# A change to a kernel

A Trainium2 kernel in raw Bass. Each change is traced through the code before it is run; then its result is given, and at the end why.

## The inputs

From the reference program:

~~~python
kernel_name = 'mk_adaln_d2_jaxref_r8_f45a03'
~~~

The reference program's inputs, by name, type and shape:

~~~text
L0_attn_data: float32 [1, 2048, 512]
L0_attn_mask: int32 [512, 512]
L0_attn_weight: float32 [512, 512]
L0_attn_bias: float32 [512]
L0_ffn_gate_w: float32 [1376, 512]
L0_ffn_up_w: float32 [1376, 512]
L0_ffn_down_w: float32 [512, 1376]
L0_ffn_gate_a: float32 [16, 512]
L0_ffn_gate_b: float32 [1376, 16]
L0_ffn_up_a: float32 [16, 512]
L0_ffn_up_b: float32 [1376, 16]
L0_ffn_down_a: float32 [16, 1376]
L0_ffn_down_b: float32 [512, 16]
L0_c: float32 [1, 512]
L0_wmod: float32 [512, 3072]
L1_attn_W_in: float32 [2048, 512]
L1_attn_conv_w: float32 [1024, 4]
L1_attn_conv_b: float32 [1024]
L1_attn_W_x: float32 [64, 1024]
L1_attn_W_dt: float32 [1024, 32]
L1_attn_b_dt: float32 [1024]
L1_attn_A_log: float32 [1024, 16]
L1_attn_D: float32 [1024]
L1_attn_W_out: float32 [512, 1024]
L1_ffn_base_W: float32 [512, 512]
L1_ffn_router_W: float32 [8, 512]
L1_ffn_lora_A: float32 [8, 512, 16]
L1_ffn_lora_B: float32 [8, 16, 512]
L1_c: float32 [1, 512]
L1_wmod: float32 [512, 3072]
~~~

## The kernel

This version passes the check below. Parts that the changes do not touch are left out, as marked.

~~~python
from contextlib import ExitStack
from concourse import mybir
F32 = mybir.dt.float32
F16 = mybir.dt.float16
I32 = mybir.dt.int32
U32 = mybir.dt.uint32
ALU = mybir.AluOpType
ACT = mybir.ActivationFunctionType
X = mybir.AxisListType.X
P = 128
T = 2048
D = 512
# ... lines 13 to 17 left out
CH = 256
# ... lines 19 to 21 left out
KI = DI // P
NS = 16
RDT = 32
TAPS = 4
# ... lines 26 to 112 left out
def setup(nc, A, W, c, sb, ps, sems):
    SLOTS = 3
# ... lines 115 to 125 left out
    scale = sb("scale", [P, 2, KD], F32, c)
# ... lines 127 to 134 left out
    S = sems("cvec_loaded silu_c_done silu_cb_done wmod_0 wmod_1 wmod_used mod_step mod_done "
             "stage_0 stage_1 stage_2 stage_pre stage_hi stage_lo lora_loaded lora_zero lora_hi lora_split lora_mm blk_loaded bias_mm "
             "mask_sums mask_mm bias_loaded row_step", c)
# ... lines 138 to 140 left out
    def piece(kind, no, src, rows, high, low, parts, ln=None):
        width = high.shape[-1]
        cuts = []
        for k in range(parts):
            hi_k, lo_k = (high[:, k], low[:, k]) if len(high.shape) == 3 else (high, low)
            col = None if ln is None else scale[0:rows, ln, (k if parts > 1 else no):(k if parts > 1 else no) + 1]
# ... lines 147 to 149 left out
        pieces.append((kind, no, parts * width, rows, src, cuts))
# ... lines 151 to 170 left out
    before = {3: ((0, 0),), 4: ((0, 1),), 5: ((0, 3),), 6: ((0, 4),), 7: ((0, 2),), 8: ((0, 5),), 9: ((1, 0),), 11: ((1, 1),),
              13: ((1, 2),), 15: ((1, 3),), 16: ((1, 4),), 17: ((1, 5),)}
    mods = [m for n in range(N) for m in before.get(n, ())]
    mod_no = {m: i for i, m in enumerate(mods)}
    PRE = ("w0", "gate", "up", "down", "wout", "base", "lb")
    pre_no = {n: i + 1 for i, n in enumerate(n for n in range(N) if kinds[n] in PRE)}
    BIAS = ("win", "base", "ra")
    bias_no = {n: i + 1 for i, n in enumerate(n for n in range(N) if kinds[n] in BIAS)}
    loras = [n for n in range(N) if kinds[n] in ("gate", "up", "down")]
    lora_no = {n: i + 1 for i, n in enumerate(loras)}
# ... lines 181 to 184 left out
    def _(sp):
# ... lines 186 to 198 left out
        for n, (kind, _, cols, rows, src, _) in enumerate(pieces):
# ... lines 200 to 211 left out
            if len(src.shape) == 3:
                dst = dst.rearrange("p (k n) -> p k n", k=src.shape[1])
            sp.dma_start(dst, src).then_inc(stage_in[n % SLOTS], 16)
            if n == 0:
                load_lora(0)
            if n == 1:
                sp.dma_start(W["ident"][:], A["ident"]).then_inc(W["const_loaded"], 16)
                sp.dma_start(W["ga_bias"][:], A["bias"].to_broadcast([P, D])).then_inc(S["bias_loaded"], 16)
# ... lines 220 to 288 left out
    def _(act):
        def split_lora(r):
# ... lines 291 to 293 left out
            for j, w in enumerate(lora_widths[r]):
                nc.scalar.activation(lora_s[:, r % 2, j, 0:w], lora_f[:, j, 0:w], ACT.Copy, scale=WS).then_inc(S["lora_hi"], 1)
# ... lines 296 to 298 left out
        for n in range(1, N):
# ... lines 300 to 309 left out
            for a, b, high, low, col in cuts:
                src = stage[0:rows, n % SLOTS, a:b]
                if col is None:
                    op = nc.scalar.activation(high, src, ACT.Copy, scale=WS)
                else:
                    op = nc.scalar.activation(high, src, ACT.Identity, scale=col)
            op.then_inc(S["stage_hi"], 1)
    @block.vector
    def _(dve):
# ... lines 319 to 330 left out
        def diagonal(dst, src, tiles):
            stepped(nc.vector.tensor_tensor(picked[:, 0:tiles], src.rearrange("p (m q) -> p m q", q=P),
                                            W["ident"][:].unsqueeze(1).to_broadcast([P, tiles, P]), ALU.mult))
            return nc.vector.tensor_reduce(dst, picked[:, 0:tiles], X, ALU.add)
        def adaln(m):
# ... lines 336 to 339 left out
            src = ps_mod[:, i % 2]
            if q in (2, 5):
                dst = W["mod0"][:, q // 3, :] if l == 0 else gate1[:, q // 3, :]
                stepped(nc.vector.tensor_scalar(sgn[:], src, 0.0, 2.0, ALU.is_ge, ALU.mult))
                stepped(nc.vector.tensor_copy(dst, src))
# ... lines 345 to 349 left out
            dst = (W["shift0"], W["scale0"], shift, scale)[2 * l + q % 3][:, ln]
            if q % 3 == 0:
                op = diagonal(dst, src, KD)
# ... lines 353 to 355 left out
            else:
                stepped(diagonal(dst, src, KD))
                op = nc.vector.tensor_scalar(dst, dst, 1.0, WS if l else 1.0, ALU.add, ALU.mult)
# ... lines 359 to 377 left out
        def split_lora(r):
            dve.wait_ge(S["lora_hi"], 2 * (r + 1))
            for j, (at, w) in enumerate(zip((64, 32), lora_widths[r])):
# ... lines 381 to 391 left out
        for n in range(N):
# ... lines 393 to 406 left out
            if kind == "mask":
                nc.vector.tensor_reduce(msum[:], st.bitcast(I32).rearrange("p (b w) -> p b w", w=32), X, ALU.add)\
# ... lines 409 to 417 left out
            elif kind in ("gate", "up", "down"):
                dve.wait_ge(S["lora_mm"], lora_no[n])
                nc.vector.scalar_tensor_tensor(st, ps_lora[0:rows, 0:cols], 1.0 / (WS * WS), st, ALU.mult, ALU.add)\
# ... lines 421 to 436 left out
def products(pe, out, left, right, first=True, last=True):
    n = len(left)
    for k, ((lh, ll), (rh, rl)) in enumerate(zip(left, right)):
# ... lines 440 to 443 left out
def layer_0(nc, A, x2_dram, W, c, sb, ps, sems):
# ... lines 445 to 466 left out
    S = sems("x_loaded xb_done stats_done aggr_done veps_done rstd_done norm_done hT_done t_mm t_hi t_lo "
             "lin_mm o_used x1_done x1r_done gu_mm sil_done hid_done hid_hi hid_lo down_mm x2_done x2_stored met_dve met_pool", c)
# ... lines 469 to 547 left out
    def _(act):
        def high(e, ln, dst):
            for t in range(TT):
                act.wait_ge(S["t_mm"], e * TT + (t + 1))
                act.wait_ge(S["t_lo"], e * TT + (t + 1))
                for k in range(KD):
                    op = nc.scalar.activation(hT[:, t, k], ps_t[:, t, k], ACT.Identity, scale=W["scale0"][:, ln, k:k + 1],
                                              bias=W["shift0"][:, ln, k:k + 1])
# ... lines 556 to 559 left out
        def silu(k, m):
# ... lines 561 to 563 left out
            nc.scalar.activation(sil[0:rows, m % RING], ps_gu[0:rows, m % 4, 0], ACT.Silu, scale=1.0 / WS)\
# ... lines 565 to 586 left out
    def _(pool):
        pool.wait_ge(W["mhalf_set"], 3)
        pool.sem_inc(S["hid_lo"], HID_LAG)
        def add_bias(n, first):
# ... lines 591 to 593 left out
            nc.gpsimd.tensor_tensor(xb[:], xa[:], W["ga_bias"][:].unsqueeze(1).to_broadcast([P, TT, D]), ALU.add)\
              .then_inc(S["xb_done"], 1)
        def inv_std(e):
            pool.wait_ge(S["aggr_done"], e * TT + TT)
            nc.gpsimd.tensor_tensor(veps[:], mv[:, :, 1], W["epsilon"][:], ALU.add).then_inc(S["veps_done"], 1)
# ... lines 599 to 627 left out
    def _(dve):
# ... lines 629 to 631 left out
        def statistics(e, src):
            for t in range(TT):
                nc.vector.bn_stats(stats[:, t], src[:, t]).then_inc(S["stats_done"], 1)
# ... lines 635 to 638 left out
        def normalise(e, src):
            dve.wait_ge(S["rstd_done"], e + 1)
            for t in range(TT):
                nc.vector.tensor_scalar(xa[:, t], src[:, t], mv[:, t, 0:1], rstd[:, t:t + 1], ALU.subtract, ALU.mult)\
# ... lines 643 to 654 left out
        def add_linear(n, first):
            for t in range(TT):
# ... lines 657 to 664 left out
                nc.vector.tensor_tensor(x1[:, t], scaled[:], xb[:, t], ALU.add).then_inc(S["x1_done"], 1)
                dve.wait_ge(S["x1_done"], n * TT + (t + 1))
        def add_swiglu(k, t, last):
# ... lines 668 to 671 left out
            nc.vector.tensor_tensor(x1r[:, t], scaled[:], x1r[:, t], ALU.add).then_inc(S["x2_done"], 1)
# ... lines 673 to 705 left out
def layer_1(nc, A, x2_dram, bt_dram, out, W, c, sb, ps, sems):
    xa = sb("xn", [P, TT, D], F32, c)
    x3 = sb("x3", [P, TT, D], F32, c)
    zb = sb("zb", [P, 2, CH], F32, c)
    b_gh = sb("b_gh", [P, KI], F32, c)
    h3_h = sb("h3_h", [P, KD, CH], F16, c)
    h3_l = sb("h3_l", [P, KD, CH], F16, c)
    taps_raw = sb("taps_raw", [P, KI, TAPS + 1], F32, c)
    taps = sb("taps", [P, KI, TAPS + 1], F32, c)
    d_vec = sb("d_vec", [P, KI], F32, c)
    diag_t = sb("diag_t", [P, KI // 2, TAPS, P], F32, c)
    b_dt = sb("b_dt", [P, KI], F32, c)
    w_dt = sb("w_dt", [RDT, DI], F32, c)
    a_log = sb("a_log", [P, KI, NS], F32, c)
    a_neg = sb("a_neg", [P, KI, NS], F32, c)
    expert = sb("expert", [P, NE], F32, c)
    hist = sb("hist", [P, KI, TAPS - 1], F32, c)
    xw = sb("xw", [P, 2, TAPS - 1 + CH], F32, c)
    cv = sb("cv", [P, 2, CH], F32, c)
    th = sb("th", [P, 2, CH], F32, c)
    u = sb("u", [P, KI, CH], F32, c)
    u_h = sb("uu_h", [P, KI, CH], F16, c)
    u_l = sb("uu_l", [P, KI, CH], F16, c)
    h4_h = u_h[:, 0:KD]
    h4_l = u_h[:, KD:2 * KD]
    ssm = sb("ssm", [P, TT, RDT + 2 * NS], F32, c)
    ssn = sb("ssn", [P, TT, RDT + 2 * NS], F32, c)
    c_cur = sb("c_cur", [P, TT, NS], F32, c)
    msq = sb("msq", [P, TT, 3], F32, c)
    mse = sb("mse", [P, TT, 3], F32, c)
    rms = sb("rms", [P, TT, 3], F32, c)
    tsb = sb("tsb", [RDT + NS, CH], F32, c)
    b_all = sb("b_all", [P, NS, CH], F32, c)
    ab = sb("ab", [P, DG, CH], F32, c)
    dt = sb("dt", [P, KI, CH], F32, c)
    dtu = sb("dtu", [P, KI, CH], F32, c)
    sg = sb("sg", [P, KI, CH], F32, c)
    da = sb("da", [P, AHEAD, DG, 1 + CH], F32, c)
    dbu = sb("dbu", [P, AHEAD, DG, 1 + CH], F32, c)
    h = sb("h", [P, 2, DG, 1 + CH], F32, c)
    carry = sb("carry", [P, STEPS, DG], F32, c)
    acc = sb("acc", [P, TT, DI], F32, c)
    y32 = sb("y32", [P, 2, CH], F32, c)
    y_h = sb("y_h", [P, KI, CH], F16, c)
    y_l = sb("y_l", [P, KI, CH], F16, c)
    stats = sb("stats1", [P, TT, 6], F32, c)
    mv = sb("mv1", [P, TT, 2], F32, c)
    veps = sb("veps1", [P, TT], F32, c)
    rstd = sb("rstd1", [P, TT], F32, c)
    rl = sb("rl", [P, TT, RA], F32, c)
    top = sb("top", [P, TT, 8], F32, c)
    top_at = sb("top_at", [P, TT, 8], U32, c)
    at = sb("at", [P, TT, 2], F32, c)
    gap = sb("gap", [P, TT], F32, c)
    e2 = sb("e2", [P, TT], F32, c)
    e2p = sb("e2p", [P, TT], F32, c)
    inv = sb("inv", [P, TT], F32, c)
    w12 = sb("w12", [P, TT, 2], F32, c)
    wd = sb("wd", [P, 2, TT, NE], F32, c)
    mid = y32[:, 0].rearrange("p (t w) -> p t w", w=ER)
    mid_h = sb("mid_h", [P, TT, P], F16, c)
    mid_l = sb("mid_l", [P, TT, P], F16, c)
    ps_h = ps("ps_h", [P, 2, TT, D], c)
    ps_m = ps("ps_m", [P, 2, D], c)
    ps_s = ps("ps_s", [P, D], c)
    ps_o = ps("ps_o1", [P, D], c)
    S = sems("w1_loaded taps_done diag_done aexp_done aneg_done zeros_done bgh_done "
             "xa_loaded x3_loaded stats_a aggr_a veps_a rstd_a norm_a "
             "stats_b aggr_b veps_b rstd_b norm_b "
             "t3_mm t3_hi t3_lo gate_mm gate_th gate_sg x_mm xw_done conv_pe conv_dve conv_step tanh_done u_done u_hi u_lo wx_mm "
             "ssm_done sq_done ms_done me_done rms_done ssn_done tsb_mm tsb_done bt_stored b_0 b_1 b_2 b_3 "
             "du_done dt_mm dt_abs dt_exp dt_ln dt_done dtu_done c_done "
             "exp_done dbu_done scan_done carry_done hT_done hT_used "
             "y_mm y_done y_hi y_lo wo_mm x3_done t4_mm t4_hi t4_lo ra_mm rl_done "
             "top_done top_at_done at_done gap_done e2_done e2p_done inv_done w1_done w2_done m1_done m2_done wd_done "
             "mid_done mid_mm mid_hi mid_lo base_mm out_done out_stored met_dve met_pe met_pool", c)
    b_in = (S["b_0"], S["b_1"], S["b_2"], S["b_3"])
    BQ = NS // 4
    LASTC = NCH - 1
    x2_v = x2_dram.rearrange("(c t p) d -> c p t d", p=P, t=TT)
    out_v = out.rearrange("a (c t p) d -> c p (a t) d", p=P, t=TT)
    USES = STEPS + NDG
    def use_of_step(s):
        return s + 1 + (s >= UB_AT)
    def use_of_init(g):
        return g * (UB_AT + 1)
    def scans_before(i, s):
        return i * STEPS + (s - AHEAD + 1)
    block = c.enter_context(nc.Block())
    @block.sync
    def _(sp):
        sp.dma_start(taps_raw[:], A["conv"]).then_inc(S["w1_loaded"], 16)
        sp.dma_start(d_vec[:], A["D"]).then_inc(S["w1_loaded"], 16)
        sp.dma_start(b_dt[:], A["b_dt"]).then_inc(S["w1_loaded"], 16)
        sp.dma_start(w_dt[:], A["W_dt"]).then_inc(S["w1_loaded"], 16)
        sp.dma_start(a_log[:], A["A_log"]).then_inc(S["w1_loaded"], 16)
        sp.dma_start(expert[:], A["expert"]).then_inc(S["w1_loaded"], 16)
        def load_xa(n):
            sp.dma_start(xa[:], x2_v[n]).then_inc(S["xa_loaded"], 16)
        def spread_b(n, first):
            sp.wait_ge(S["tsb_done"], n + 1)
            sp.dma_start(bt_dram[n].rearrange("a (s t) -> (a s) t", s=NS), tsb[RDT:RDT + NS, :]).then_inc(S["bt_stored"], 16)
            sp.wait_ge(S["bt_stored"], n * 16 + 16)
            for q in range(4):
                if not first:
                    sp.wait_ge(S["dbu_done"], (n - 1) * STEPS + (NS + BQ * q + BQ))
                sp.dma_start(b_all[:, BQ * q:BQ * q + BQ, :],
                             bt_dram[n][:, BQ * q * CH:(BQ * q + BQ) * CH].to_broadcast([P, BQ * CH])
                             .rearrange("p (s t) -> p s t", s=BQ)).then_inc(b_in[q], 16)
        def iteration(i, p, n, first, second):
            if n is not None:
                if first or second:
                    sp.wait_ge(S["t3_mm"], n * TT)
                else:
                    sp.wait_ge(S["t4_mm"], p * TT)
                load_xa(n)
            if p is not None:
                if not second:
                    sp.wait_ge(S["out_stored"], p * 16)
                sp.dma_start(x3[:], x2_v[p]).then_inc(S["x3_loaded"], 16)
            if n is not None:
                spread_b(n, False)
            if p is not None:
                store(p)
        def store(p):
            sp.wait_ge(S["out_done"], value(p, TT, 1))
            sp.dma_start(out_v[p], x3[:]).then_inc(S["out_stored"], 16)
        load_xa(0)
        spread_b(0, True)
        iteration(0, None, 1, True, False)
        iteration(1, 0, 2, False, True)
        with sp.Fori(2, LASTC) as i:
            iteration(i, i - 1, i + 1, False, False)
        iteration(LASTC, LASTC - 1, None, False, False)
        sp.wait_ge(S["out_stored"], LASTC * 16)
        sp.dma_start(x3[:], x2_v[LASTC]).then_inc(S["x3_loaded"], 16)
        store(LASTC)
        sp.wait_ge(S["out_stored"], NCH * 16)
    def at_slot(table, s, lag=1):
        return table.get(s - lag, ())
    @block.tensor
    def _(pe):
        last_s = [None]
        def take_s(sem, val):
            if last_s[0] is not None:
                pe.wait_ge(*last_s[0])
            last_s[0] = (sem, val)
# ... lines 853 to 864 left out
        def x_tile(n, m, first):
# ... lines 866 to 868 left out
            else:
                pe.wait_ge(S["xw_done"], n * (3 * KI) + 3 * (m - 1))
# ... lines 871 to 875 left out
        def gate_tile(n, m):
            if m == 0:
                pe.wait_ge(S["ssm_done"], n + 1)
            elif m == 1:
                pe.wait_ge(S["xw_done"], n * (3 * KI) + 3 * KI)
# ... lines 881 to 900 left out
        def wx(n):
            pe.wait_ge(S["xw_done"], n * (3 * KI) + 3 * (KI - 1))
# ... lines 903 to 915 left out
        def convolve(n, m):
            if m % 2:
                return
            take_s(S["tanh_done"], value(n, KI, m))
            pe.wait_ge(S["xw_done"], n * (3 * KI) + (3 * m + 2))
            for tap in range(TAPS):
                mm = pe.matmul(ps_s[:, 0:CH], diag_t[:, m // 2, tap], xw[:, m % 2, tap:tap + CH], start=(tap == 0),
                               stop=(tap == TAPS - 1))
            mm.then_inc(S["conv_pe"], 1)
# ... lines 925 to 994 left out
        def iteration(i, p, n, first, second):
            for s in range(STEPS):
# ... lines 997 to 1008 left out
                if n is not None:
                    for t in T3_AT.get(s, ()):
                        turn_in_a(n, t)
                    for m in at_slot(XT_AT, s):
                        convolve(n, m)
# ... lines 1014 to 1037 left out
                        for m in GA_AT.get(s, ()):
                            gate_tile(n, m)
                if p is not None and s == MID_AT:
                    turn_mid(p)
                if p is not None:
                    for q in BASE_AT.get(s, ()):
                        experts(p, q)
        pe.wait_ge(S["diag_done"], KI // 2 * TAPS)
        pe.wait_ge(S["w1_loaded"], 16 * 6)
        for t in range(TT):
            turn_in_a(0, t)
        for m in range(KI):
            x_tile(0, m, True)
            if m:
                convolve(0, m - 1)
        convolve(0, KI - 1)
        wx(0)
        turn_tsb(0)
        gate_tile(0, 0)
        gate_tile(0, 1)
        for m in range(DG):
            dt_tile(0, m)
        gate_tile(0, 2)
        gate_tile(0, 3)
        iteration(0, None, 1, True, False)
        iteration(1, 0, 2, False, True)
        with pe.Fori(2, LASTC) as i:
            last_s[0] = (S["mid_lo"], i - 1)
            iteration(i, i - 1, i + 1, False, False)
        last_s[0] = (S["mid_lo"], LASTC - 1)
        iteration(LASTC, LASTC - 1, None, False, False)
        for m in range(DG, KI):
            turn_y(LASTC, m)
        for q in range(4 * TT):
            out_projection(LASTC, q, False)
        for t in range(TT):
            turn_in_b(LASTC, t)
        pe.wait_ge(S["t4_lo"], NCH * TT)
        router(LASTC)
        turn_mid(LASTC)
        for q in range(2 * TT):
            experts(LASTC, q)
    @block.scalar
    def _(act):
        def exps(i, s, first):
            g, st = s // NS, s % NS
            if not (first and s < AHEAD):
                act.wait_ge(S["scan_done"], scans_before(i, s))
            if not first:
                act.wait_ge(S["carry_done"], (i - 1) * STEPS + (s + 1))
            nc.scalar.activation(dbu[:, s % AHEAD, :, 0], carry[:, s, :], ACT.Copy)
            if st == 0:
                act.wait_ge(S["dt_done"], i * 2 + (g + 1))
            for j in range(DG):
                m = g * DG + j
                ex = nc.scalar.activation(da[:, s % AHEAD, j, 1:], dt[:, m], ACT.Exp, scale=a_neg[:, m, st:st + 1])
            ex.then_inc(S["exp_done"], 1)
        def high(n, t, mm, hi, dst, src):
            act.wait_ge(mm, n * TT + (t + 1))
            nc.scalar.activation(dst[:, :, t * P:(t + 1) * P], src[:].rearrange("p (k q) -> p k q", k=KD), ACT.Copy)\
              .then_inc(hi, 1)
        def x_in(n, m, first):
            act.wait_ge(S["x_mm"], value(n, KI, m))
            if not (first and m < 2):
                act.wait_ge(S["conv_dve"] if m % 2 else S["conv_pe"], n * (KI // 2) + (m // 2))
            nc.scalar.activation(xw[:, m % 2, 0:TAPS - 1], hist[:, m], ACT.Copy).then_inc(S["xw_done"], 1)
            bias = W["b_in"][:, m:m + 1]
            nc.scalar.activation(xw[:, m % 2, TAPS - 1:], ps_m[:, m % 2, 0:CH], ACT.Identity, scale=1.0 / WS, bias=bias)\
              .then_inc(S["xw_done"], 1)
            act.wait_ge(S["xw_done"], n * (3 * KI) + (3 * m + 1))
            nc.scalar.activation(hist[:, m], ps_m[:, m % 2, CH - TAPS + 1:CH], ACT.Identity, scale=1.0 / WS, bias=bias)\
              .then_inc(S["xw_done"], 1)
        def x_tanh(n, m, first):
            act.wait_ge(S["conv_dve"] if m % 2 else S["conv_pe"], n * (KI // 2) + (m // 2 + 1))
            if not (first and m < 2):
                act.wait_ge(S["u_done"], n * KI + (m - 1))
            if not first and m < 2:
                act.wait_ge(S["gate_sg"], n * KI + (m - 1))
            bias = taps[:, m, TAPS:TAPS + 1]
            if m % 2:
                nc.scalar.activation(th[:, m % 2], cv[:, m % 2], ACT.Tanh).then_inc(S["tanh_done"], 1)
                return
            nc.scalar.activation(cv[:, m % 2], ps_s[:, 0:CH], ACT.Identity, bias=bias)
            nc.scalar.activation(th[:, m % 2], ps_s[:, 0:CH], ACT.Tanh, bias=bias).then_inc(S["tanh_done"], 1)
        def u_high(n, m):
            act.wait_ge(S["u_done"], value(n, KI, m))
            nc.scalar.activation(u_h[:, m], u[:, m], ACT.Copy).then_inc(S["u_hi"], 1)
        def gate_tanh(i, m, first=False):
            act.wait_ge(S["gate_mm"], value(i, KI, m))
            if m < 2:
                act.wait_ge(S["u_done"], i * KI + (KI - 1 + m))
            if not (first and m < 2):
                act.wait_ge(S["gate_sg"], i * KI + (m - 1))
            nc.scalar.activation(th[:, m % 2], ps_m[:, m % 2, 0:CH], ACT.Tanh, scale=0.5 / WS, bias=b_gh[:, m:m + 1])
            nc.scalar.activation(zb[:, m % 2], ps_m[:, m % 2, 0:CH], ACT.Identity, scale=1.0 / WS,
                                 bias=W["b_in"][:, KI + m:KI + m + 1]).then_inc(S["gate_th"], 1)
        def dt_abs(n, m, first=False):
            act.wait_ge(S["dt_mm"], value(n, KI, m))
            if m == DG:
                act.wait_ge(S["hT_done"], n * USES + 1)
            if m == 0 and not first:
                act.wait_ge(S["hT_done"], (n - 1) * USES + (use_of_init(1) + 1))
            nc.scalar.activation(dt[:, m], ps_m[:, m % 2, 0:CH], ACT.Identity, bias=b_dt[:, m:m + 1])
            nc.scalar.activation(ab[:, m % DG], ps_m[:, m % 2, 0:CH], ACT.Abs, bias=b_dt[:, m:m + 1]).then_inc(S["dt_abs"], 1)
        def dt_log(n, g):
            act.wait_ge(S["dt_abs"], n * KI + (g + 1) * DG)
            nc.scalar.activation(ab[:], ab[:], ACT.Exp, scale=-1.0).then_inc(S["dt_exp"], 1)
            act.wait_ge(S["dt_exp"], n * 2 + (g + 1))
            nc.scalar.activation(ab[:], ab[:], ACT.Ln, bias=1.0).then_inc(S["dt_ln"], 1)
        def d_u(n, g):
            act.wait_ge(S["dt_done"], n * 2 + (g + 1))
            if g == 0:
                act.wait_ge(S["u_done"], n * KI + KI)
            for j in range(DG):
                m = g * DG + j
                op = nc.scalar.activation(ab[:, j], u[:, m], ACT.Copy, scale=d_vec[:, m:m + 1])
            op.then_inc(S["du_done"], 1)
        def ssm_in(n):
            act.wait_ge(S["wx_mm"], n + 1)
            nc.scalar.activation(ssm[:].rearrange("p t w -> p (t w)"), ps_m[:, 0, 0:TT * 64], ACT.Copy, scale=1.0 / WS)\
              .then_inc(S["ssm_done"], 1)
        def tsb_in(n):
            act.wait_ge(S["tsb_mm"], n + 1)
            nc.scalar.activation(tsb[:], ps_s[0:RDT + NS, 0:CH], ACT.Copy).then_inc(S["tsb_done"], 1)
        def y_high(i, m):
            act.wait_ge(S["y_done"], value(i, KI, m))
            nc.scalar.activation(y_h[:, m], y32[:, m % 2], ACT.Copy).then_inc(S["y_hi"], 1)
        def router_in(p):
            act.wait_ge(S["ra_mm"], p + 1)
            nc.scalar.activation(rl[:].rearrange("p t w -> p (t w)"), ps_o[:, 0:TT * RA], ACT.Copy, scale=1.0 / WS)\
              .then_inc(S["rl_done"], 1)
        def router_exp(p):
            act.wait_ge(S["gap_done"], p + 1)
            nc.scalar.activation(e2[:], gap[:], ACT.Exp).then_inc(S["e2_done"], 1)
        def mid_high(p):
            act.wait_ge(S["mid_mm"], p + 1)
            nc.scalar.activation(mid_h[:].rearrange("p t w -> p (t w)"), ps_s[:, 0:TT * P], ACT.Copy).then_inc(S["mid_hi"], 1)
        def others(i, p, n, first, s):
            for m in at_slot(DTB_AT, s, 2):
                dt_abs(i, m)
            if s == 4:
                dt_log(i, 1)
            if s == 6:
# ... lines 1181 to 1262 left out
    def _(pool):
# ... lines 1264 to 1273 left out
        def inv_std(n, aggr, ve, rs):
            pool.wait_ge(aggr, n * TT + TT)
            nc.gpsimd.tensor_tensor(veps[:], mv[:, :, 1], W["epsilon"][:], ALU.add).then_inc(ve, 1)
# ... lines 1277 to 1311 left out
        def iteration(i, p, n, first):
            for s in range(STEPS):
                db(i, s, first)
                if s:
                    others(i, p, n, first, s - 1)
            others(i, p, n, first, STEPS - 1)
        inv_std(0, S["aggr_a"], S["veps_a"], S["rstd_a"])
        for m in range(KI):
            u_low(0, m)
        rms_pow(0)
        dt_u(0, 0)
        iteration(0, None, 1, True)
        iteration(1, 0, 2, False)
        with pool.Fori(2, LASTC) as i:
            iteration(i, i - 1, i + 1, False)
        iteration(LASTC, LASTC - 1, None, False)
        for m in range(DG, KI):
            y_low(LASTC, m)
        inv_std(LASTC, S["aggr_b"], S["veps_b"], S["rstd_b"])
    @block.vector
    def _(dve):
        def scans(i, s, first):
            dve.wait_ge(S["exp_done"], value(i, STEPS, s))
            dve.wait_ge(S["dbu_done"], value(i, STEPS, s))
            if not (first and s < 2):
                dve.wait_ge(S["carry_done"], i * STEPS + (s - 1))
            hs, das, dbs = (x.rearrange("p j t -> p (j t)") for x in (h[:, s % 2], da[:, s % AHEAD], dbu[:, s % AHEAD]))
            nc.vector.tensor_tensor_scan(hs, das, dbs, 0.0, ALU.mult, ALU.add)\
              .then_inc(S["scan_done"], 1)
        def add_state(i, s):
            g, st, use = s // NS, s % NS, use_of_step(s)
            dve.wait_ge(S["hT_done"], value(i, USES, use))
            dve.wait_ge(S["hT_used"], i * USES + use)
            for t in range(TT):
                part = acc[:, t, g * DG * P:(g + 1) * DG * P]
                op = nc.vector.scalar_tensor_tensor(part, ps_h[:, use % 2, t], c_cur[:, t, st:st + 1], part,
                                                    ALU.mult, ALU.add)
            op.then_inc(S["hT_used"], 1)
        def keep_state(i, s):
            dve.wait_ge(S["scan_done"], value(i, STEPS, s))
            nc.vector.tensor_copy(carry[:, s, :], h[:, s % 2, :, CH]).then_inc(S["carry_done"], 1)
        def start_acc(i, g, first):
            use = use_of_init(g)
            dve.wait_ge(S["hT_done"], value(i, USES, use))
            if not first:
                dve.wait_ge(S["y_mm"], (i - 1) * KI + (g + 1) * DG)
            for t in range(TT):
                cp = nc.vector.tensor_copy(acc[:, t, g * DG * P:(g + 1) * DG * P], ps_h[:, use % 2, t])
            cp.then_inc(S["hT_used"], 1)
        def keep_c(i, first):
            if not first:
                dve.wait_ge(S["hT_used"], i * USES)
            nc.vector.tensor_copy(c_cur[:], ssn[:, :, RDT + NS:]).then_inc(S["c_done"], 1)
            dve.wait_ge(S["c_done"], i + 1)
        def statistics(n, src, st, ag):
            for t in range(TT):
                nc.vector.bn_stats(stats[:, t], src[:, t]).then_inc(st, 1)
            for t in range(TT):
                dve.wait_ge(st, n * TT + (t + 1))
                dve.sem_inc(S["met_dve"], 1)
                nc.vector.bn_aggr(mv[:, t], stats[:, t]).then_inc(ag, 1)
        def normalise(n, src, rs, norm):
            dve.wait_ge(rs, n + 1)
            for t in range(TT):
                nc.vector.tensor_scalar(xa[:, t], src[:, t], mv[:, t, 0:1], rstd[:, t:t + 1], ALU.subtract, ALU.mult)\
                  .then_inc(norm, 1)
        def low(n, t, hi, lo, src, dst, bank):
            dve.wait_ge(hi, n * TT + (t + 1))
            tok = slice(t * P, (t + 1) * P)
            nc.vector.tensor_tensor(dst[:, :, tok], bank[:].rearrange("p (k q) -> p k q", k=KD), src[:, :, tok],
                                    ALU.subtract).then_inc(lo, 1)
        def convolve(n, m, first):
            if m % 2 == 0:
                return
            dve.wait_ge(S["xw_done"], n * (3 * KI) + (3 * m + 2))
            if not (first and m < 2):
                dve.wait_ge(S["u_done"], n * KI + (m - 1))
            for a, tap in enumerate(range(TAPS - 1, -1, -1)):
                w = taps[:, m, tap:tap + 1]
                src = xw[:, m % 2, tap:tap + CH]
                if a == 0:
                    op = nc.vector.tensor_scalar(cv[:, m % 2], src, w, taps[:, m, TAPS:TAPS + 1], ALU.mult, ALU.add)
                else:
                    dve.wait_ge(S["conv_step"], n * (3 * (KI // 2)) + (3 * (m // 2) + a))
                    op = nc.vector.scalar_tensor_tensor(cv[:, m % 2], src, w, cv[:, m % 2], ALU.mult, ALU.add)
                op.then_inc(S["conv_dve"] if a == TAPS - 1 else S["conv_step"], 1)
        def make_u(n, m):
            dve.wait_ge(S["tanh_done"], value(n, KI, m))
            nc.vector.scalar_tensor_tensor(u[:, m], th[:, m % 2], 1.0, cv[:, m % 2], ALU.add, ALU.mult).then_inc(S["u_done"], 1)
        def make_sg(i, m, first=False):
            dve.wait_ge(S["gate_th"], value(i, KI, m))
            if not first:
                dve.wait_ge(S["y_done"], (i - 1) * KI + (m + 1))
            nc.vector.scalar_tensor_tensor(sg[:, m], th[:, m % 2], 1.0, zb[:, m % 2], ALU.add, ALU.mult).then_inc(S["gate_sg"], 1)
        def dt_add(n, g):
            dve.wait_ge(S["dt_ln"], n * 2 + (g + 1))
            grp = slice(g * DG, (g + 1) * DG)
            nc.vector.scalar_tensor_tensor(dt[:, grp], dt[:, grp], 0.0, ab[:], ALU.max, ALU.add).then_inc(S["dt_done"], 1)
        def mean_squares(n):
            dve.wait_ge(S["ssm_done"], n + 1)
            nc.vector.tensor_tensor(ssn[:], ssm[:], ssm[:], ALU.mult).then_inc(S["sq_done"], 1)
            dve.wait_ge(S["sq_done"], n + 1)
            nc.vector.tensor_reduce(msq[:, :, 0:1], ssn[:, :, 0:RDT].unsqueeze(2), X, ALU.add).then_inc(S["ms_done"], 1)
            nc.vector.tensor_reduce(msq[:, :, 1:3], ssn[:, :, RDT:].rearrange("p t (b s) -> p t b s", b=2), X, ALU.add)\
              .then_inc(S["ms_done"], 1)
            dve.wait_ge(S["ms_done"], n * 2 + 2)
            nc.vector.tensor_scalar(mse[:, :, 0:1], msq[:, :, 0:1], 1.0 / RDT, RMS_EPS, ALU.mult, ALU.add).then_inc(S["me_done"], 1)
            nc.vector.tensor_scalar(mse[:, :, 1:3], msq[:, :, 1:3], 1.0 / NS, RMS_EPS, ALU.mult, ALU.add).then_inc(S["me_done"], 1)
        def rms_apply(n):
            dve.wait_ge(S["rms_done"], n + 1)
            nc.vector.tensor_tensor(ssn[:, :, 0:RDT], ssm[:, :, 0:RDT], rms[:, :, 0:1].to_broadcast([P, TT, RDT]), ALU.mult)\
              .then_inc(S["ssn_done"], 1)
            nc.vector.tensor_tensor(ssn[:, :, RDT:].rearrange("p t (b s) -> p t b s", b=2),
                                    ssm[:, :, RDT:].rearrange("p t (b s) -> p t b s", b=2),
                                    rms[:, :, 1:3].unsqueeze(3).to_broadcast([P, TT, 2, NS]), ALU.mult).then_inc(S["ssn_done"], 1)
        def make_y(i, m, first):
            dve.wait_ge(S["y_mm"], value(i, KI, m))
            if not (first and m < 2):
                dve.wait_ge(S["y_lo"], i * KI + (m - 1))
            nc.vector.scalar_tensor_tensor(y32[:, m % 2], ps_s[:, 0:CH], 0.5, sg[:, m], ALU.mult, ALU.mult)\
              .then_inc(S["y_done"], 1)
        def add_out_projection(p, t):
            dve.wait_ge(S["wo_mm"], value(p, TT, t))
            dve.wait_ge(S["x3_loaded"], p * 16 + 16)
            nc.vector.scalar_tensor_tensor(x3[:, t], ps_o[:], 1.0 / WS, x3[:, t], ALU.mult, ALU.add).then_inc(S["x3_done"], 1)
        def choose(p):
            dve.wait_ge(S["rl_done"], p + 1)
            dve.sem_inc(S["met_dve"], 1)
            for t in range(TT):
                nc.vector.max(top[:, t], rl[:, t, 0:NE]).then_inc(S["top_done"], 1)
            for t in range(TT):
                dve.wait_ge(S["top_done"], p * TT + (t + 1))
                dve.sem_inc(S["met_dve"], 1)
                nc.vector.max_index(top_at[:, t], top[:, t], rl[:, t, 0:NE]).then_inc(S["top_at_done"], 1)
            nc.vector.tensor_tensor(gap[:], top[:, :, 1], top[:, :, 0], ALU.subtract).then_inc(S["gap_done"], 1)
            dve.wait_ge(S["top_at_done"], p * TT + TT)
            nc.vector.tensor_copy(at[:], top_at[:, :, 0:2]).then_inc(S["at_done"], 1)
        def weigh(p):
            dve.wait_ge(S["e2_done"], p + 1)
            nc.vector.tensor_scalar(e2p[:], e2[:], 1.0, None, ALU.add).then_inc(S["e2p_done"], 1)
            dve.wait_ge(S["e2p_done"], p + 1)
            nc.vector.reciprocal(inv[:], e2p[:]).then_inc(S["inv_done"], 1)
            dve.wait_ge(S["inv_done"], p + 1)
            nc.vector.tensor_scalar(w12[:, :, 0], inv[:], 2.0, None, ALU.mult).then_inc(S["w1_done"], 1)
            dve.wait_ge(S["w1_done"], p + 1)
            nc.vector.tensor_tensor(w12[:, :, 1], w12[:, :, 0], e2[:], ALU.mult).then_inc(S["w2_done"], 1)
            dve.wait_ge(S["w2_done"], p + 1)
            dve.wait_ge(S["at_done"], p + 1)
            for t in range(TT):
                for b in range(2):
                    nc.vector.tensor_scalar(wd[:, b, t], expert[:], at[:, t, b:b + 1], w12[:, t, b:b + 1],
                                            ALU.is_equal, ALU.mult).then_inc(S["m1_done"], 1)
            dve.wait_ge(S["m1_done"], p * (2 * TT) + 2 * TT)
            nc.vector.tensor_tensor(wd[:, 0], wd[:, 0], wd[:, 1], ALU.add).then_inc(S["wd_done"], 1)
            dve.wait_ge(S["wd_done"], p + 1)
            nc.vector.tensor_tensor(mid.rearrange("p t (e r) -> p t e r", e=NE),
                                    rl[:, :, NE:].rearrange("p t (e r) -> p t e r", e=NE),
                                    wd[:, 0].unsqueeze(3).to_broadcast([P, TT, NE, LORA]), ALU.mult).then_inc(S["mid_done"], 1)
        def mid_low(p):
            dve.wait_ge(S["mid_hi"], p + 1)
            nc.vector.tensor_tensor(mid_l[:].rearrange("p t w -> p (t w)"), ps_s[:, 0:TT * P],
                                    mid_h[:].rearrange("p t w -> p (t w)"), ALU.subtract).then_inc(S["mid_lo"], 1)
        def add_experts(p, t):
            dve.wait_ge(S["base_mm"], value(p, TT, t))
            nc.vector.scalar_tensor_tensor(x3[:, t], ps_o[:], 1.0 / WS, x3[:, t], ALU.mult, ALU.add).then_inc(S["out_done"], 1)
        def iteration(i, p, n, first, second):
            for s in range(STEPS):
                scans(i, s, first)
                if s == 0 and not first:
                    add_state(i - 1, STEPS - 1)
                if s == 0:
                    keep_c(i, first)
                if s == 1:
                    start_acc(i, 0, first)
                if s == UB_AT + 1:
                    start_acc(i, 1, first)
                if s:
                    add_state(i, s - 1)
                keep_state(i, s)
                if s == 3:
                    dt_add(i, 1)
                if p is not None:
                    for m in at_slot(YB_AT, s):
                        make_y(p, m, False)
                if n is not None and s == 1:
                    dve.wait_ge(S["xa_loaded"], n * 16 + 16)
                    statistics(n, xa, S["stats_a"], S["aggr_a"])
                if n is not None and s == 2:
                    normalise(n, xa, S["rstd_a"], S["norm_a"])
                for m in at_slot(GB_AT, s, 2):
                    make_sg(i, m, first)
                if n is not None:
                    for t in at_slot(T3_AT, s):
                        low(n, t, S["t3_hi"], S["t3_lo"], h3_h, h3_l, ps_s)
                    for m in at_slot(XT_AT, s, 4):
                        make_u(n, m)
                    for m in at_slot(XT_AT, s, 2):
                        convolve(n, m, False)
                if p is not None and s == 8:
                    add_out_projection(p, 0)
                if p is not None and s == 16:
                    add_out_projection(p, 1)
                if p is not None and s == 17:
                    dve.wait_ge(S["x3_done"], p * TT + TT)
                    statistics(p, x3, S["stats_b"], S["aggr_b"])
                if p is not None and s == 18:
                    normalise(p, x3, S["rstd_b"], S["norm_b"])
                for m in at_slot(YA_AT, s):
                    make_y(i, m, first)
                if n is not None:
                    for m in at_slot(GA_AT, s, 2):
                        make_sg(n, m)
                if n is not None and s == WX_AT + 2:
                    mean_squares(n)
                if n is not None and s == WX_AT + 3:
                    rms_apply(n)
                if p is not None:
                    for t in at_slot(T4_AT, s):
                        low(p, t, S["t4_hi"], S["t4_lo"], h4_h, h4_l, ps_o)
                if p is not None and s == RA_AT + 1:
                    choose(p)
                if p is not None and s == RA_AT + 2:
                    weigh(p)
                if n is not None and s == 29:
                    dt_add(n, 0)
                if p is not None and s == MID_AT + 1:
                    mid_low(p)
                if p is not None:
                    for q in at_slot(BASE_AT, s):
                        if q % 2:
                            add_experts(p, q // 2)
        nc.vector.memset(da[:, :, :, 0], 0.0).then_inc(S["zeros_done"], 1)
        nc.vector.memset(hist[:], 0.0).then_inc(S["zeros_done"], 1)
        nc.vector.memset(carry[:], 0.0).then_inc(S["zeros_done"], 1)
        dve.wait_ge(S["w1_loaded"], 16 * 6)
        nc.vector.tensor_scalar(taps[:], taps_raw[:], 0.5, None, ALU.mult).then_inc(S["taps_done"], 1)
        dve.wait_ge(S["taps_done"], 1)
        for m in range(0, KI, 2):
            for tap in range(TAPS):
                nc.vector.tensor_scalar(diag_t[:, m // 2, tap], W["ident"][:], taps[:, m, tap:tap + 1], None, ALU.mult)\
                  .then_inc(S["diag_done"], 1)
        nc.vector.tensor_scalar(b_gh[:], W["b_in"][:, KI:], 0.5, None, ALU.mult).then_inc(S["bgh_done"], 1)
        dve.wait_ge(S["aexp_done"], 1)
        nc.vector.tensor_scalar(a_neg[:], a_neg[:], -1.0, None, ALU.mult).then_inc(S["aneg_done"], 1)
        dve.wait_ge(S["taps_done"], 1)
        dve.wait_ge(S["zeros_done"], 3)
        dve.wait_ge(S["xa_loaded"], 16)
        statistics(0, xa, S["stats_a"], S["aggr_a"])
        normalise(0, xa, S["rstd_a"], S["norm_a"])
        for t in range(TT):
            low(0, t, S["t3_hi"], S["t3_lo"], h3_h, h3_l, ps_s)
        for m in range(KI):
            convolve(0, m, True)
            make_u(0, m)
        mean_squares(0)
        rms_apply(0)
        make_sg(0, 0, True)
        make_sg(0, 1, True)
        dt_add(0, 0)
        make_sg(0, 2, True)
        make_sg(0, 3, True)
        iteration(0, None, 1, True, False)
        iteration(1, 0, 2, False, True)
        with dve.Fori(2, LASTC) as i:
            iteration(i, i - 1, i + 1, False, False)
        iteration(LASTC, LASTC - 1, None, False, False)
        add_state(LASTC, STEPS - 1)
        for m in range(DG, KI):
            make_y(LASTC, m, False)
        for t in range(TT):
            add_out_projection(LASTC, t)
        dve.wait_ge(S["x3_done"], NCH * TT)
        statistics(LASTC, x3, S["stats_b"], S["aggr_b"])
        normalise(LASTC, x3, S["rstd_b"], S["norm_b"])
        for t in range(TT):
            low(LASTC, t, S["t4_hi"], S["t4_lo"], h4_h, h4_l, ps_o)
        choose(LASTC)
        weigh(LASTC)
        mid_low(LASTC)
        for t in range(TT):
            add_experts(LASTC, t)
def kernel(**inputs):
    import numpy as np
    import concourse.bacc as bacc
    from concourse.bass_utils import run_bass_kernel_spmd
    I = {k: np.asarray(v) for k, v in inputs.items()}
    arrays = {
        "x": I["L0_attn_data"].reshape(T, D),
        "mask": I["L0_attn_mask"].T, "w0": I["L0_attn_weight"].T, "bias": I["L0_attn_bias"].reshape(1, D),
        "gate_w": I["L0_ffn_gate_w"].T, "up_w": I["L0_ffn_up_w"].T, "down_w": I["L0_ffn_down_w"].T,
        "gate_a": I["L0_ffn_gate_a"], "gate_b": I["L0_ffn_gate_b"].T,
        "up_a": I["L0_ffn_up_a"], "up_b": I["L0_ffn_up_b"].T,
        "down_a": I["L0_ffn_down_a"], "down_b": I["L0_ffn_down_b"].T,
        "c": np.stack([I["L0_c"].reshape(KD, P), I["L1_c"].reshape(KD, P)]).transpose(2, 0, 1),
        "wmod0": I["L0_wmod"], "wmod1": I["L1_wmod"],
        "W_in": I["L1_attn_W_in"].T,
        "conv": np.concatenate([I["L1_attn_conv_w"], I["L1_attn_conv_b"].reshape(DI, 1)], axis=1)
        .reshape(KI, P, TAPS + 1).transpose(1, 0, 2),
        "W_x": I["L1_attn_W_x"].T, "W_dt": I["L1_attn_W_dt"].T,
        "b_dt": I["L1_attn_b_dt"].reshape(KI, P).T,
        "A_log": I["L1_attn_A_log"].reshape(KI, P, NS).transpose(1, 0, 2),
        "D": I["L1_attn_D"].reshape(KI, P).T,
        "W_out": I["L1_attn_W_out"].T, "base_W": I["L1_ffn_base_W"].T,
        "router_A": np.concatenate([I["L1_ffn_router_W"].T, I["L1_ffn_lora_A"].transpose(1, 0, 2).reshape(D, ER)], axis=1),
        "lora_B": I["L1_ffn_lora_B"].reshape(ER, D),
        "ident": np.eye(P, dtype=np.float32),
        "blk32": np.kron(np.eye(P // 32, dtype=np.float32), np.ones((32, 32), np.float32)),
        "expert": np.tile(np.arange(NE, dtype=np.float32), (P, 1)),
    }
    nc = bacc.Bacc("TRN2", target_bir_lowering=False, num_devices=1, dynamic_dma_scratch_size=1024)
    A, feed = {}, {}
    for name, a in arrays.items():
        a = np.ascontiguousarray(a)
        feed[f"in_{name}"] = a
        A[name] = nc.dram_tensor(f"in_{name}", a.shape, mybir.dt.from_np(a.dtype), kind="ExternalInput").ap()
    for name in ("mask", "w0", "wmod0", "wmod1", "W_out", "base_W", "W_x", "router_A"):
        A[name] = A[name].rearrange("(k p) n -> p k n", p=P)
    for name in ("gate_w", "up_w", "W_in"):
        A[name] = A[name].rearrange("(k p) n -> k p n", p=P)
    out = nc.dram_tensor("out", (1, T, D), F32, kind="ExternalOutput").ap()
    build(nc, A, out)
    r = run_bass_kernel_spmd(nc, [feed], core_ids=[0])
    return r.results[0]["out"]
~~~

## The check

Each version is built for the chip and then run in the instruction-level simulator with its race detector on. The run must end, and the outputs must be finite and agree with the reference within bounds. A version can fail by a data race, a semaphore race, a deadlock, NaN or inf, wrong values, a read of memory that it has not written, or a refusal by the build. The simulator fills memory that was never written with NaN and refuses most reads of bytes that still belong to an earlier tile.

## Change 1, to the kernel above

~~~diff
--- before.py
+++ after.py
@@ -1107,6 +1107,11 @@
             act.wait_ge(S["xw_done"], n * (3 * KI) + (3 * m + 1))
             nc.scalar.activation(hist[:, m], ps_m[:, m % 2, CH - TAPS + 1:CH], ACT.Identity, scale=1.0 / WS, bias=bias)\
               .then_inc(S["xw_done"], 1)
+            if m % 2:
+                if not (first and m < 2):
+                    act.wait_ge(S["u_done"], n * KI + (m - 1))
+                nc.scalar.activation(cv[:, m % 2], xw[:, m % 2, TAPS - 1:], ACT.Identity, scale=taps[:, m, TAPS - 1:TAPS],
+                                     bias=taps[:, m, TAPS:TAPS + 1]).then_inc(S["conv_step"], 1)
         def x_tanh(n, m, first):
             act.wait_ge(S["conv_dve"] if m % 2 else S["conv_pe"], n * (KI // 2) + (m // 2 + 1))
             if not (first and m < 2):
@@ -1380,20 +1385,14 @@
             tok = slice(t * P, (t + 1) * P)
             nc.vector.tensor_tensor(dst[:, :, tok], bank[:].rearrange("p (k q) -> p k q", k=KD), src[:, :, tok],
                                     ALU.subtract).then_inc(lo, 1)
-        def convolve(n, m, first):
+        def convolve(n, m):
             if m % 2 == 0:
                 return
-            dve.wait_ge(S["xw_done"], n * (3 * KI) + (3 * m + 2))
-            if not (first and m < 2):
-                dve.wait_ge(S["u_done"], n * KI + (m - 1))
-            for a, tap in enumerate(range(TAPS - 1, -1, -1)):
+            for a, tap in enumerate(range(TAPS - 2, -1, -1), 1):
                 w = taps[:, m, tap:tap + 1]
                 src = xw[:, m % 2, tap:tap + CH]
-                if a == 0:
-                    op = nc.vector.tensor_scalar(cv[:, m % 2], src, w, taps[:, m, TAPS:TAPS + 1], ALU.mult, ALU.add)
-                else:
-                    dve.wait_ge(S["conv_step"], n * (3 * (KI // 2)) + (3 * (m // 2) + a))
-                    op = nc.vector.scalar_tensor_tensor(cv[:, m % 2], src, w, cv[:, m % 2], ALU.mult, ALU.add)
+                dve.wait_ge(S["conv_step"], n * (3 * (KI // 2)) + (3 * (m // 2) + a))
+                op = nc.vector.scalar_tensor_tensor(cv[:, m % 2], src, w, cv[:, m % 2], ALU.mult, ALU.add)
                 op.then_inc(S["conv_dve"] if a == TAPS - 1 else S["conv_step"], 1)
         def make_u(n, m):
             dve.wait_ge(S["tanh_done"], value(n, KI, m))
@@ -1506,7 +1505,7 @@
                     for m in at_slot(XT_AT, s, 4):
                         make_u(n, m)
                     for m in at_slot(XT_AT, s, 2):
-                        convolve(n, m, False)
+                        convolve(n, m)
                 if p is not None and s == 8:
                     add_out_projection(p, 0)
                 if p is not None and s == 16:
@@ -1561,7 +1560,7 @@
         for t in range(TT):
             low(0, t, S["t3_hi"], S["t3_lo"], h3_h, h3_l, ps_s)
         for m in range(KI):
-            convolve(0, m, True)
+            convolve(0, m)
             make_u(0, m)
         mean_squares(0)
         rms_apply(0)
~~~

### Trace

1. The diff, hunk by hunk.
 - `x_in` (ACT): for odd `m`, adds a wait on `u_done` and an `activation` Identity. It reads `xw[:, m % 2, TAPS - 1:]`, `taps[:, m, 3:4]` and `taps[:, m, 4:5]`, writes `cv[:, m % 2]`, and increments `conv_step`.
 - `convolve` (DVE): drops the `first` argument, the wait on `xw_done` at `3 * m + 2`, the wait on `u_done` and the a = 0 `tensor_scalar`. The loop becomes a = 1, 2, 3 over taps 2, 1, 0.
 - Two call sites of `convolve` lose the argument.

2. Call sites and arithmetic. Both printed DVE calls now pass two arguments. The PE `convolve(n, m)` is another function in another scope. The old tap a = 0 was tap 3, source `xw[:, 1, 3:3 + CH]`, times `taps[:, m, 3]` plus `taps[:, m, 4]`. The new ACT form is `Identity(scale * in + bias)` over columns 3 to 258, 256 wide, with the same two columns. `enumerate(range(2, -1, -1), 1)` gives (1,2), (2,1), (3,0), so a = 3 still raises `conv_dve`. The values agree to fp32 rounding.

3. Operands. ACT reads and writes SBUF in fp32, with `[P, 1]` pointer scale and bias, the kind already used as `scale=a_neg[...]` and `bias=taps[...]`. The Trainium skill's ScalarE page lists per-partition pointers for both. The operands are legal.

4. Are `taps` ready when ACT first uses them? DVE writes them and raises `taps_done`; the diagonal products follow after its wait on `taps_done`. PE does `pe.wait_ge(S["diag_done"], KI // 2 * TAPS)` before any `x_tile`. ACT waits on `x_mm` at `value(n, KI, m)` at the top of `x_in`. The chain taps, diag_done, x_mm, ACT orders the read. Closed by those lines.

5. Counting `conv_step`. Each odd `m` before: DVE a = 0, 1, 2, three increments. Now: one from ACT, two from DVE, three again. At n = 0, m = 1 the waits are 1, 2, 3; at m = 3 they are 4, 5, 6; for n = 1, m = 1 the base is `3 * (KI // 2)`. Each tile still supplies exactly what the next wait expects.

6. Can ACT's increment be mixed with DVE's, now that two engines raise `conv_step`? For m = 3 ACT first waits on `conv_dve` at 1, in the line `if not (first and m < 2)`. That is raised by a = 3 of m = 1, which DVE issues only after `conv_step` reached 3. So ACT's fourth increment comes after the first three. For n = 1, m = 1, the wait is `conv_dve` at `KI // 2`, the same chain. Ordered, no semaphore race found here.

7. Write of `cv[:, 1]` against earlier readers. The odd tile two before is read by ACT's Tanh and by DVE's `make_u`. The new wait `u_done` at `n * KI + (m - 1)` for m = 3, n = 0 is 2, which means u tiles 0 and 1 are finished. `make_u(1)` itself waited on `tanh_done`, so the Tanh read is over as well. At m = 1, n = 1 the value is KI, all tiles of n = 0. The gate users touch `th` and `zb`, not `cv`. Closed.

8. Could that new wait on ACT stop the run? It needs ACT's `x_tanh(n, m - 2)` to have been issued before `x_in(n, m)`. ACT's prologue order is among the left-out lines, so nothing is concluded from it. In the printed DVE order, `make_u(0, m - 2)` comes before `convolve(0, m)`, which is compatible with the wait.

9. Who writes `xw[:, 1, 3:]` before the new read, and what orders the read? For n = 0, m = 1 the ACT stream is:
 - copy `hist` into `xw[:, 1, 0:3]`, raising `xw_done` to 4 (tile 0 left 3);
 - Identity from `ps_m` into `xw[:, 1, 3:]`, raising it to 5;
 - `act.wait_ge(S["xw_done"], n * (3 * KI) + (3 * m + 1))`, that is 4;
 - Identity into `hist[:, 1]`, raising it to 6;
 - the new Identity, reading `xw[:, 1, 3:]`.
 The wait at 4 covers the three-column copy only. The bytes now read belong to the increment that makes 5, and ACT never waits for 5. The wait on `u_done` is skipped at m = 1 with `first`.

10. Does program order on ACT settle this? The queue is FIFO in issue, but the Trainium skill's VectorE page reports that a same-engine read-after-write without a semaphore can be stale, and names a ScalarE accumulator output read as the next `scale` as an example. The same kernel waits in this situation: `dt_log` waits on `dt_exp` between its Exp and its Ln on `ab`, both on ACT, and `x_in` waits even between reading `hist` and overwriting it. One instruction, the `hist` Identity, stands between; the VectorE page's note that an intervening op removes the effect is a measurement for DVE, not an ordering the race detector can take as a semaphore edge.

11. Do later trips get the missing order some other way? At n = 0, m = 3 ACT waits on `u_done` at 2, raised by `make_u` for tile 1. That says nothing of tile 3's write into `xw`, which would raise `xw_done` to 11. The gap recurs on every odd tile of every chunk.

12. The removed DVE wait. Old `convolve` waited on `xw_done` at `3 * m + 2`, so that both writes into `xw` were known to be complete. Now DVE waits on `conv_step`, raised by the new ACT instruction. DVE reads `xw[:, 1, 2:258]` at a = 1, mostly the body that ACT never waited for. The three-column prefix is covered through ACT's wait at 4; the body is ordered only if completion of the new ACT instruction is taken to imply the earlier one. This is a second unordered pair from the same missing wait.

13. Reuse of `xw[:, 1]` at the next odd tile: ACT waits on `conv_dve`, whose a = 3 op follows the new ACT read through `conv_step`. This holds.

14. Weighing. Counts, values, `taps` and `cv` reuse hold. The fault present on every odd tile, first at n = 0, m = 1, is the read of `xw[:, m % 2, TAPS - 1:]` on ACT with only the value `3 * m + 1` awaited where `3 * m + 2` marks its writer. The forecast is that the race detector reports this write and read as unordered, before any output is compared.

Verdict before the run: it fails with a data race (chance of passing: 8 in 100).

### Result

The version failed with a data race.

~~~text
RaceCondition: Single-core race (core 0)
READ(xw) without proper synchronization with prior op WRITE(xw) which is Activation instruction #380, but this READ is only synchronized with Activation instructions through #379.
Prior Instruction I-5933 : ACT Activation out=[dt.float32@xw_set+262:[[518, 128], [1, 256]]] in=[dt.float32@ps_m_set+512:[[1024, 128], [1, 256]], dt.float32@b_in_set+1:[[16, 128], [1, 1]], 0.015625, 0] func=ActivationFunctionType.Identity  update:S[xw_done]++1
Current Instruction I-5936 : ACT Activation out=[dt.float32@cv_set+256:[[512, 128], [1, 256]]] in=[dt.float32@xw_set+262:[[518, 128], [1, 256]], dt.float32@taps_set+9:[[40, 128], [1, 1]], dt.float32@taps_set+8:[[40, 128], [1, 1]], 0] func=ActivationFunctionType.Identity  update:S[conv_step]++1
~~~

## Trying a fix

Step 9 found it, with step 12 for DVE: I-5933 is the body write that raises `xw_done` to 5, and I-5936 is the new read. Activation #379 fits the wait at 4. The missing wait is `3 * m + 2`; on ACT it serves both readers.

~~~diff
--- before.py
+++ after.py
@@ -1109,4 +1109,5 @@
               .then_inc(S["xw_done"], 1)
             if m % 2:
+                act.wait_ge(S["xw_done"], n * (3 * KI) + (3 * m + 2))
                 if not (first and m < 2):
                     act.wait_ge(S["u_done"], n * KI + (m - 1))
~~~

The wait counts the body write before the new read, and `conv_step` then carries that order to the DVE taps. It awaits only increments already issued on ACT, so it adds no deadlock, and no count changes. The remaining risk is the change's own `u_done` wait on ACT: if a left-out line issues `x_tanh(n, m - 2)` after `x_in(n, m)`, the run stops. The printed lags make that less likely than a pass. Chance of passing: 79 in 100.

The patched version deadlocked.

~~~text
DeadlockException: Deadlock detected!
simulate(): machine quiescent with 11 timeline(s) still parked — deadlock:
  Core 0: ACT waits for DVE, DVE waits for ACT.
  The program has branches, so an instruction said to be still to come may never run.
  Core 0: ACT is stuck at I-6224 (Activation, kernel.py:1114): u_done (Sem184) is 9 and must be >= 10. DVE I-8777 (TensorScalarPtr, kernel.py:1400) would add 1, but DVE is stuck at it; 22 more instructions would add to it.
  Core 0: DVE is stuck at I-8777 (TensorScalarPtr, kernel.py:1400): tanh_done (Sem183) is 9 and must be >= 10. ACT I-6228 (Activation, kernel.py:1124) would add 1, but comes 2 instructions after I-6224, where ACT is stuck; 22 more instructions would add to it.
[cut]
~~~

### A second try, on top of the first

The first fault is gone and another that it hid now shows. ACT I-6224 is the change's cv write: `u_done` >= 10 is `n * KI + (m - 1)` at n = 1, m = 3, with KI = 8. DVE I-8777 is `make_u(1, 1)`, parked on `tanh_done` 10. ACT I-6228, the odd Tanh of `x_tanh(1, 1)`, would raise it but stands behind I-6224, so `x_in(1, 3)` is issued before `x_tanh(1, 1)`. Dropping the wait would race, since that Tanh and `make_u` still read `cv[:, 1]`. The write must move behind `x_tanh(n, m - 2)` yet stay before `x_tanh(n, m)`, and before `x_in(n, m + 2)`, which waits for tile m's `conv_dve`. The end of `x_tanh(n, m - 1)` likely suits every odd tile. With `first` it stays in `x_in`, where the prologue passed.

~~~diff
--- before.py
+++ after.py
@@ -1108,10 +1108,12 @@
             nc.scalar.activation(hist[:, m], ps_m[:, m % 2, CH - TAPS + 1:CH], ACT.Identity, scale=1.0 / WS, bias=bias)\
               .then_inc(S["xw_done"], 1)
-            if m % 2:
-                act.wait_ge(S["xw_done"], n * (3 * KI) + (3 * m + 2))
-                if not (first and m < 2):
-                    act.wait_ge(S["u_done"], n * KI + (m - 1))
-                nc.scalar.activation(cv[:, m % 2], xw[:, m % 2, TAPS - 1:], ACT.Identity, scale=taps[:, m, TAPS - 1:TAPS],
-                                     bias=taps[:, m, TAPS:TAPS + 1]).then_inc(S["conv_step"], 1)
+            if first and m % 2:
+                last_tap(n, m, first)
+        def last_tap(n, m, first):
+            act.wait_ge(S["xw_done"], n * (3 * KI) + (3 * m + 2))
+            if not (first and m < 2):
+                act.wait_ge(S["u_done"], n * KI + (m - 1))
+            nc.scalar.activation(cv[:, m % 2], xw[:, m % 2, TAPS - 1:], ACT.Identity, scale=taps[:, m, TAPS - 1:TAPS],
+                                 bias=taps[:, m, TAPS:TAPS + 1]).then_inc(S["conv_step"], 1)
         def x_tanh(n, m, first):
             act.wait_ge(S["conv_dve"] if m % 2 else S["conv_pe"], n * (KI // 2) + (m // 2 + 1))
@@ -1126,4 +1128,6 @@
             nc.scalar.activation(cv[:, m % 2], ps_s[:, 0:CH], ACT.Identity, bias=bias)
             nc.scalar.activation(th[:, m % 2], ps_s[:, 0:CH], ACT.Tanh, bias=bias).then_inc(S["tanh_done"], 1)
+            if not first:
+                last_tap(n, m + 1, False)
         def u_high(n, m):
             act.wait_ge(S["u_done"], value(n, KI, m))
~~~

ACT now issues the Tanh of tile m - 2 before waiting for its `make_u`, and DVE reaches that `make_u` before `convolve` of tile m, so the cycle opens. Each odd tile still gives three `conv_step` increments. The risk is in left-out lines: a wide gap in `XT_AT` could issue `x_tanh(n, m - 1)` before `x_in(n, m)`, or another ACT wait could close a new cycle. The adjacency of I-6224 and I-6228 makes a pass the likelier outcome. Chance of passing: 72 in 100.

The patched version passed the check.

The run confirms that both faults are gone with the two patches together; the patched version was not run on a chip. ACT still does tap 3 of every odd tile. After the prologue the tap also waits behind the Tanh of tile m - 1, an order its data do not need. That place was chosen on a guess at left-out ACT lines. The first try's "it serves both readers" overstates the need: a wait on a later ACT increment already covers DVE's read of `xw`.

## Why change 1 failed

The rule for the race comes from the message: issue order on ACT does not count as synchronisation for a read after a write. Before the change the reader was DVE, behind a wait for the body's own increment.

The hidden fault has a rule too: an engine may not wait for something that its own later instruction has to set going. The `u_done` wait was harmless on DVE, where `make_u` of tile m - 2 is issued before `convolve` of tile m. Moved into `x_in` on ACT, it stood ahead of the Tanh that this `make_u` needs.

Harm from the race on a chip is unclear. The Trainium skill's VectorE page measured stale same-engine reads, but says that one intervening DVE op removes them. Here the `hist` Identity stands between on ACT, a case it does not settle; not run.

The trace in hindsight. The forecast was right. Step 9 decided it: its counts 4, 5, 4 and 6 recount correctly. Step 10 held that issue order with one instruction between is no semaphore edge for the detector; the message confirms it. Step 8 asked whether the new `u_done` wait could stop the run and drew nothing from the left-out ACT order; the run of the first try answered yes, at tile 3 of chunk 1, past the prologue that the step looked at. The second unordered pair of step 12 is false: a wait on a later ACT compute instruction covers the earlier compute instructions on ACT. The passing kernel relies on this where `make_u` reads the even `cv`, which ACT writes without an increment, behind the `tanh_done` of the Tanh after it.

To carry over. When an operation moves to the engine that wrote its input, check that something before the new read shows the write whose bytes are read complete, for instance a wait that counts its increment or that of a later compute instruction on the engine that wrote them. Then check, in the loop as well as in the prologue, that no moved wait stands ahead of an instruction on the same engine that it depends on.
